# A change to a kernel

A Trainium2 kernel in Tile for eight cores. Each change is traced through the code before it is run; then its result is given, and at the end why.

## The inputs

From the reference program:

~~~python
kernel_name = 'mk_prb_d1_jaxref_r4_0041d0'
~~~

The reference program's inputs, by name, type and shape, before any split over the cores:

~~~text
L0_attn_x: bfloat16 [4, 2048, 256]
L0_attn_w_q: bfloat16 [256, 256]
L0_attn_w_k: bfloat16 [256, 256]
L0_attn_w_v: bfloat16 [256, 256]
L0_attn_w_o: bfloat16 [256, 256]
L0_ffn_weight: bfloat16 [256, 256]
L0_ffn_bias: bfloat16 [256]
L0_ffn_delta_w: bfloat16 [256, 8]
L0_ffn_delta_act: bfloat16 [1]
~~~

## The kernel

This version passes the check below.

~~~python
import math
import concourse.bass as bass
import concourse.tile as tile
from concourse import mybir
F32 = mybir.dt.float32
BF16 = mybir.dt.bfloat16
I16 = mybir.dt.int16
I32 = mybir.dt.int32
ALU = mybir.AluOpType
ACTF = mybir.ActivationFunctionType
AX = mybir.AxisListType
N_CORES = 8
HEADS, HD, D = 16, 16, 256
OWN = 1024
NKT = 16
NPAIR = 8
LN2 = math.log(2.0)
QSCALE = 0.25 * 128.0 / LN2
EXP_SCALE = LN2 / 128.0
MARGIN = 70.0
SHIFTS = (0, 43, 85)
Y_BIAS = 16045.7606
D_KTS = (1, 4, 7, 10, 13)
GROUPS5 = (((0, 2), 1), ((3, 5), 4), ((6, 8), 7), ((9, 11), 10), ((12, 14, 15), 13))
def input_shard_spec():
    return {"L0_attn_x": (("core_a", "core_b"), None, None)}
def kernel(tc, ins, outs):
    nc = tc.nc
    out = outs[0]
    xf = ins["L0_attn_x"][:, :, :].flatten_outer_dims()
    pid = nc.sync.partition_id()
    cst = tc.alloc_tile_pool(name="cst", bufs=1)
    wrk = tc.alloc_tile_pool(name="wrk", bufs=3)
    pp = tc.alloc_tile_pool(name="pp", bufs=11)
    pd = tc.alloc_tile_pool(name="pd", bufs=4)
    ps_a = tc.alloc_tile_pool(name="ps_a", bufs=2, space=bass.MemoryType.PSUM)
    ps_d = tc.alloc_tile_pool(name="ps_d", bufs=3, space=bass.MemoryType.PSUM)
    ps_o = tc.alloc_tile_pool(name="ps_o", bufs=1, space=bass.MemoryType.PSUM)
    pools = [ps_o, ps_d, ps_a, pd, pp, wrk, cst]
    def misc_ps(shape, dtype=F32):
        return ps_d.tile(shape, dtype, tag="d", name="misc")
    def big_ps(shape):
        return ps_a.tile(shape, F32, tag="a", name="big")
    x_sb = cst.tile([128, 16, D], BF16, name="x_sb")
    own0 = nc.sync.snap((pid % 2) * OWN)
    oth0 = nc.sync.snap(OWN - (pid % 2) * OWN)
    for g in range(4):
        base = own0 if g < 2 else oth0
        rows = xf[bass.ds(base + (g % 2) * 512, 512), :]
        nc.sync.dma_start(
            out=x_sb[:, g * 4 : g * 4 + 4, :],
            in_=rows.rearrange("(t p) d -> p t d", p=128),
        )
    wraw = {}
    for nm in ("w_k", "w_q", "w_v", "w_o"):
        t = cst.tile([128, 2, D], BF16, name=nm)
        nc.scalar.dma_start(out=t[:], in_=ins["L0_attn_" + nm][:, :].rearrange("(c p) i -> p c i", p=128))
        wraw[nm] = t
    nc.scalar.preload_act_table_set("natural_log_exp_and_others")
    wf_raw = cst.tile([128, 2, D], BF16, name="wf_raw")
    nc.sync.dma_start(out=wf_raw[:], in_=ins["L0_ffn_weight"][:, :].rearrange("(c p) i -> p c i", p=128))
    dw = cst.tile([128, 2, 8], BF16, name="dw")
    nc.sync.dma_start(out=dw[:], in_=ins["L0_ffn_delta_w"][:, :].rearrange("(c p) i -> p c i", p=128))
    bias_sb = cst.tile([1, D], BF16, name="bias_sb")
    nc.sync.dma_start(out=bias_sb[:], in_=ins["L0_ffn_bias"][:].rearrange("(a i) -> a i", a=1))
    da = cst.tile([128, 1], BF16, name="da")
    nc.sync.dma_start(out=da[:], in_=ins["L0_ffn_delta_act"][:].rearrange("(a i) -> a i", a=1).to_broadcast([128, 1]))
    ones_f = cst.tile([128, 128], F32, name="ones_f")
    nc.vector.memset(ones_f[:], 1.0)
    id_f = cst.tile([128, 128], F32, name="id_f")
    ident = cst.tile([128, 128], BF16, name="ident")
    for dst in (ident, id_f):
        nc.gpsimd.affine_select(out=dst[:], in_=ones_f[:], compare_op=ALU.is_equal, fill=0.0, base=0,
                                pattern=[[-1, 128]], channel_multiplier=1)
    eps_t = cst.tile([128, 1], F32, name="eps_t")
    nc.vector.memset(eps_t[:], 1e-5)
    tiny_t = cst.tile([128, 1], F32, name="tiny_t")
    nc.vector.memset(tiny_t[:], 1e-18)
    wqt = cst.tile([128, 2, HEADS, 32], BF16, name="wqt")
    wkt = cst.tile([128, 2, HEADS, 32], BF16, name="wkt")
    e_k = cst.tile([128, 1], F32, name="e_k")
    ones512 = cst.tile([1, 128], BF16, name="ones512")
    v_sb = cst.tile([128, NKT, HEADS, 32], BF16, name="v_sb")
    cpl = cst.tile([128, 8, HEADS, 32], BF16, name="cpl")
    sel = cst.tile([128, 2, 17], BF16, name="sel")
    nc.vector.memset(cpl[:], 0.0)
    nc.vector.memset(v_sb[:, :, :, 16:32], 1.0)
    nc.gpsimd.memset(wkt[:], 0.0)
    nc.gpsimd.memset(wqt[:], 0.0)
    nc.gpsimd.memset(ones512[:], 1.0)
    for j in range(2):
        nc.gpsimd.tensor_add(sel[:, j, :], ident[:, 32 * j : 32 * j + 17],
                             ident[:, 64 + 32 * j : 64 + 32 * j + 17])
    mv = cst.tile([128, 16, 2], F32, name="mv")
    rstd = cst.tile([128, 16], F32, name="rstd")
    nbias = cst.tile([128, 16], F32, name="nbias")
    xt = cst.tile([128, 2, 2048], BF16, name="xt")
    def bn(g):
        for t in range(4 * g, 4 * g + 4):
            st = wrk.tile([128, 6], F32, tag="bn", name="st")
            nc.vector.bn_stats(st[:], x_sb[:, t, :])
            nc.vector.bn_aggr(mv[:, t, :], st[:])
    xns = {}
    def normalize(g):
        sl = slice(4 * g, 4 * g + 4)
        lnv = wrk.tile([128, 4], F32, tag="lnv", name="lnv")
        nc.scalar.activation(lnv[:], mv[:, sl, 1], ACTF.Ln, bias=eps_t[:])
        nc.scalar.activation(rstd[:, sl], lnv[:], ACTF.Exp, scale=-0.5)
        nc.vector.scalar_tensor_tensor(nbias[:, sl], mv[:, sl, 0], -1.0, rstd[:, sl], op0=ALU.mult, op1=ALU.mult)
        xns[g] = wrk.tile([128, 4, D], BF16, tag="xn", name="xn_bf", bufs=2)
        for t in range(4 * g, 4 * g + 4):
            eng = nc.vector if t % 4 < 3 else nc.gpsimd
            eng.tensor_scalar(xns[g][:, t - 4 * g, :], x_sb[:, t, :], rstd[:, t : t + 1], nbias[:, t : t + 1],
                              op0=ALU.mult, op1=ALU.add)
    def transpose_x(g):
        tp = misc_ps([128, 2, 512], BF16)
        for i in range(4):
            for fc in range(2):
                nc.tensor.transpose(tp[:, fc, i * 128 : (i + 1) * 128],
                                    xns[g][:, i, fc * 128 : (fc + 1) * 128], ident[:])
        nc.scalar.copy(xt[:, :, g * 512 : (g + 1) * 512], tp[:])
    def transpose_w(src):
        tp = misc_ps([128, 2, D], BF16)
        for fc in range(2):
            for c in range(2):
                nc.tensor.transpose(tp[:, fc, c * 128 : (c + 1) * 128], src[:, c, fc * 128 : (fc + 1) * 128], ident[:])
        return tp
    def simple_t(nm):
        t = cst.tile([128, 2, D], BF16, name=nm + "t")
        nc.scalar.copy(t[:], transpose_w(wraw[nm])[:])
        return t
    def pad_heads(dst, src):
        for fc in range(2):
            nc.gpsimd.tensor_copy(dst[:, fc, :, 0:16], src[:, fc, :].rearrange("p (h d) -> p h d", h=HEADS))
    k2 = cst.tile([128, 16, HEADS], F32, name="k2")
    q2 = cst.tile([128, 8, HEADS], F32, name="q2")
    def norms2(wt, t2, dst):
        ps = misc_ps([128, 2, D])
        for i in range(2):
            t = 2 * t2 + i
            for fc in range(2):
                nc.tensor.matmul(ps[:, i, :], lhsT=xt[:, fc, t * 128 : (t + 1) * 128], rhs=wt[:, fc, :],
                                 start=fc == 0, stop=fc == 1)
        sq = wrk.tile([128, 2, D], F32, tag="sq", name="sq", bufs=4)
        nc.scalar.activation(sq[:], ps[:], ACTF.Square)
        return lambda: nc.vector.tensor_reduce(dst, sq[:].rearrange("p t (h d) -> p t h d", h=HEADS), axis=AX.X,
                                               op=ALU.add)
    def norms_k(t2):
        return norms2(wkf, t2, k2[:, 2 * t2 : 2 * t2 + 2, :])
    def norms_q(t2):
        return norms2(wqf, t2, q2[:, 2 * t2 : 2 * t2 + 2, :])
    lnk = cst.tile([128, HEADS], F32, name="lnk")
    lnq = cst.tile([128, 8, HEADS], F32, name="lnq")
    def shifts():
        kmx = cst.tile([128, HEADS], F32, name="kmx")
        nc.vector.tensor_reduce(kmx[:], k2[:].rearrange("p t h -> p h t"), axis=AX.X, op=ALU.max)
        tp = misc_ps([16, 128])
        yield
        nc.tensor.transpose(tp[:], kmx[:], id_f[:])
        km1 = cst.tile([16, 1], F32, name="km1")
        nc.vector.tensor_reduce(km1[:], tp[:], axis=AX.X, op=ALU.max)
        kd = cst.tile([16, 16], F32, name="kd")
        nc.vector.tensor_scalar_mul(kd[:], id_f[0:16, 0:16], km1[:])
        kb = misc_ps([128, 16])
        nc.tensor.matmul(kb[:], lhsT=ones_f[0:16, :], rhs=kd[:], start=True, stop=True)
        yield
        nc.scalar.activation(lnk[:], kb[:], ACTF.Ln, bias=tiny_t[:])
        nc.vector.tensor_add(lnq[:], lnq[:], lnk[:].unsqueeze(1).to_broadcast([128, 8, HEADS]))
        nc.scalar.activation(lnq[:], lnq[:], ACTF.Exp, scale=0.5)
        nc.vector.tensor_scalar(cpl[:, :, :, 16], lnq[:], -1.0, 4.0 * MARGIN, op0=ALU.mult, op1=ALU.add)
    qts, kts = [], []
    for p in range(NPAIR):
        qts.append(cst.tile([128, OWN], BF16, name=f"qt{p}"))
        kts.append(cst.tile([128, OWN], BF16, name=f"kt{p}"))
    xt_kt = xt[:].rearrange("p f (a b t) -> p f a b t", b=2, t=128)
    def proj_k_mm(ps, p, m):
        for fc in range(2):
            for c in range(2):
                nc.tensor.matmul(ps[64 * c : 64 * c + 64, :],
                                 lhsT=wkt[:, fc, 2 * p : 2 * p + 2, :].rearrange("p h d -> p (h d)"),
                                 rhs=xt_kt[:, fc, 4 * m : 4 * m + 4, c, :], start=fc == 0, stop=fc == 1)
    def proj_k_copy(eng, dst, src):
        if eng == "act":
            nc.scalar.activation(dst, src, ACTF.Identity, bias=e_k[:])
        else:
            nc.vector.tensor_scalar_add(dst, src, e_k[:])
    def proj_k(p, eng):
        ps = big_ps([128, 2, 512])
        for m in range(2):
            proj_k_mm(ps[:, m, :], p, m)
        proj_k_copy(eng, kts[p][:], ps[:].rearrange("p a b -> p (a b)"))
    def proj_k_half(p, m):
        ps = misc_ps([128, 512])
        proj_k_mm(ps, p, m)
        proj_k_copy("dve", kts[p][:, m * 512 : (m + 1) * 512], ps[:])
    def proj_q(p, qb, eng):
        ps = misc_ps([128, 512])
        for fc in range(2):
            for c in range(2):
                o = ps[64 * c : 64 * c + 64, :]
                nc.tensor.matmul(o, lhsT=wqt[:, fc, 2 * p : 2 * p + 2, :].rearrange("p h d -> p (h d)"),
                                 rhs=xt[:, fc, qb * 512 : (qb + 1) * 512], start=fc == 0, stop=fc == 1)
            if fc == 1:
                continue
            for t in range(4):
                for c in range(2):
                    o = ps[64 * c : 64 * c + 64, :]
                    nc.tensor.matmul(o[:, t * 128 : (t + 1) * 128],
                                     lhsT=cpl[:, qb * 4 + t, 2 * p : 2 * p + 2, :].rearrange("p h d -> p (h d)"),
                                     rhs=ident[:], start=False, stop=False)
            yield
        dst = qts[p][:, qb * 512 : (qb + 1) * 512]
        if eng == "act":
            nc.scalar.mul(dst, ps[:], QSCALE)
        else:
            nc.vector.tensor_scalar_mul(dst, ps[:], QSCALE)
        yield
    def proj_v(k4):
        ps = big_ps([128, 4, D])
        for i in range(4):
            kt = 4 * k4 + i
            for fc in range(2):
                nc.tensor.matmul(ps[:, i, :], lhsT=xt[:, fc, kt * 128 : (kt + 1) * 128], rhs=wvt[:, fc, :],
                                 start=fc == 0, stop=fc == 1)
        src = ps[:].rearrange("p k (h d) -> p (k h) d", h=HEADS)
        dst = v_sb[:, 4 * k4 : 4 * k4 + 4, :, 0:16].rearrange("p k h d -> p (k h) d")
        nc.scalar.copy(dst, src)
    v_x = cst.tile([128, len(D_KTS), 2, HEADS, 32], BF16, name="v_x")
    def scaled_v(i):
        for z in range(2):
            nc.gpsimd.tensor_scalar(v_x[:, i, z, :, :], v_sb[:, D_KTS[i], :, :], 2.0 ** (-SHIFTS[z + 1] / 128.0), 0.0,
                                    op0=ALU.mult, op1=ALU.add)
    E = mybir.EngineType
    region = tc.manual_schedule(engines={E.PE, E.Activation, E.DVE})
    region.__enter__()
    bn(0)
    wkf = simple_t("w_k")
    wqf = simple_t("w_q")
    pad_heads(wkt, wkf)
    pad_heads(wqt, wqf)
    normalize(0)
    bn(1)
    wvt = simple_t("w_v")
    transpose_x(0)
    normalize(1)
    reds = [norms_k(0), norms_q(0), norms_k(1), norms_q(1)]
    bn(2)
    transpose_x(1)
    for f in reds:
        f()
    normalize(2)
    reds = [norms_k(2), norms_q(2), norms_k(3), norms_q(3)]
    bn(3)
    transpose_x(2)
    proj_v(0)
    for f in reds:
        f()
    normalize(3)
    reds = [norms_k(4), norms_k(5)]
    proj_v(1)
    transpose_x(3)
    for f in reds:
        f()
    nc.scalar.activation(lnq[:], q2[:], ACTF.Ln, bias=tiny_t[:])
    nc.vector.tensor_reduce(e_k[:], id_f[:, 16:128:32], axis=AX.X, op=ALU.add)
    for f in [norms_k(6), norms_k(7)]:
        f()
    sh = shifts()
    next(sh)
    proj_k(0, "act")
    next(sh)
    proj_v(2)
    for _ in sh:
        pass
    for _ in proj_q(0, 0, "dve"):
        pass
    proj_v(3)
    proj_k(1, "dve")
    proj_k(2, "act")
    for i in range(len(D_KTS)):
        scaled_v(i)
    wot = simple_t("w_o")
    def fp4_quant(xs, dst_q, n):
        mg = wrk.tile([128, n], I32, tag="mg", name="mg", bufs=1)
        nc.vector.tensor_single_scalar(mg[:], xs.bitcast(I32), 0x7F800000, op=ALU.bitwise_and)
        mgf = wrk.tile([128, n], F32, tag="mgf", name="mgf", bufs=1)
        nc.vector.tensor_scalar(mgf[:], mg[:].bitcast(F32), 1.0, 1.5 * 2.0**22, op0=ALU.max, op1=ALU.mult)
        nc.gpsimd.tensor_add(xs, xs, mgf[:])
        nc.gpsimd.tensor_sub(dst_q, xs, mgf[:])
        yield
        yield
    def block_scale(src3, nb, scale_out, inv_out, fac):
        am = wrk.tile([128, nb], F32, tag="am", name="am")
        nc.vector.tensor_reduce(am[:], src3, axis=AX.X, op=ALU.max, apply_absolute_value=True)
        nc.vector.tensor_scalar_max(am[:], am[:], 1e-30)
        ei = wrk.tile([128, nb], I32, tag="ei", name="ei")
        nc.vector.tensor_single_scalar(ei[:], am[:].bitcast(I32), 0x7F800000, op=ALU.bitwise_and)
        nc.vector.tensor_scalar_mul(scale_out, ei[:].bitcast(F32), 0.25)
        sf = wrk.tile([128, nb], F32, tag="sf", name="sf")
        if fac is None:
            nc.vector.tensor_copy(sf[:], scale_out)
        elif fac.shape[-1] == 1:
            nc.vector.tensor_scalar_mul(sf[:], scale_out, fac)
        else:
            nc.vector.tensor_mul(sf[:], scale_out, fac)
        nc.vector.reciprocal(inv_out, sf[:])
        return sf
    def exp2_tanh(dst, src, n):
        a = wrk.tile([128, n], F32, tag="et", name="et")
        nc.scalar.activation(a[:], src, ACTF.Exp, scale=8.0)
        nc.vector.tensor_scalar_add(a[:], a[:], 1.0)
        nc.vector.reciprocal(a[:], a[:])
        nc.vector.tensor_scalar(a[:], a[:], -LN2, 0.5 * LN2, op0=ALU.mult, op1=ALU.add)
        nc.scalar.activation(dst, a[:], ACTF.Exp)
    fac_a = cst.tile([128, 1], F32, name="fac_a")
    exp2_tanh(fac_a[:], da[:], 1)
    fac_w = cst.tile([128, 16], F32, name="fac_w")
    exp2_tanh(fac_w[:], dw[:].rearrange("p c b -> p (c b)"), 16)
    wfq = cst.tile([128, 2, D], BF16, name="wfq")
    wft = cst.tile([128, 2, D], BF16, name="wft")
    def ffn_weight():
        n = 2 * D
        w32 = wrk.tile([128, n], F32, tag="xs", name="w32", bufs=2)
        src3 = wf_raw[:].rearrange("p c (b k) -> p (c b) k", k=32)
        sc = wrk.tile([128, 16], F32, tag="sc", name="sc")
        inv = wrk.tile([128, 16], F32, tag="inv", name="inv")
        sf = block_scale(src3, 16, sc[:], inv[:], fac_w[:])
        nc.vector.tensor_scalar_mul(sf[:], sf[:], fac_a[:])
        w3 = w32[:].rearrange("p (b k) -> p b k", k=32)
        nc.gpsimd.tensor_mul(w3, src3, inv[:].unsqueeze(2).to_broadcast([128, 16, 32]))
        yield
        yield
        yield
        nc.vector.tensor_scalar(w32[:], w32[:], 6.0, -6.0, op0=ALU.min, op1=ALU.max)
        q = wrk.tile([128, n], F32, tag="q", name="q", bufs=2)
        yield from fp4_quant(w32[:], q[:], n)
        nc.gpsimd.tensor_mul(wfq[:].rearrange("p c (b k) -> p (c b) k", k=32), q[:].rearrange("p (b k) -> p b k", k=32),
                             sf[:].unsqueeze(2).to_broadcast([128, 16, 32]))
        yield
        yield
        yield
        nc.vector.tensor_copy(wft[:], transpose_w(wfq)[:])
        yield
    xq_t = cst.tile([128, 2, OWN], BF16, name="xq_t")
    def ffn_act(t2):
        n = 2 * D
        xs = wrk.tile([128, n], F32, tag="xs", name="xs", bufs=2)
        for i in range(2):
            t = 2 * t2 + i
            nc.gpsimd.tensor_scalar(xs[:, i * D : (i + 1) * D], x_sb[:, t, :], rstd[:, t : t + 1], nbias[:, t : t + 1],
                                    op0=ALU.mult, op1=ALU.add)
        yield
        x3 = xs[:].rearrange("p (b k) -> p b k", k=32)
        sc = wrk.tile([128, 16], F32, tag="sc", name="sc")
        inv = wrk.tile([128, 16], F32, tag="inv", name="inv")
        block_scale(x3, 16, sc[:], inv[:], fac_a[:])
        nc.gpsimd.tensor_mul(x3, x3, inv[:].unsqueeze(2).to_broadcast([128, 16, 32]))
        yield
        yield
        yield
        nc.vector.tensor_scalar(xs[:], xs[:], 6.0, -6.0, op0=ALU.min, op1=ALU.max)
        q = wrk.tile([128, n], F32, tag="q", name="q", bufs=2)
        yield from fp4_quant(xs[:], q[:], n)
        xq = wrk.tile([128, n], BF16, tag="xq", name="xq", bufs=2)
        nc.gpsimd.tensor_mul(xq[:].rearrange("p (b k) -> p b k", k=32), q[:].rearrange("p (b k) -> p b k", k=32),
                             sc[:].unsqueeze(2).to_broadcast([128, 16, 32]))
        yield
        yield
        tp = misc_ps([128, 2, D], BF16)
        for fc in range(2):
            for i in range(2):
                nc.tensor.transpose(tp[:, fc, i * 128 : (i + 1) * 128],
                                    xq[:, i * D + fc * 128 : i * D + (fc + 1) * 128], ident[:])
        nc.vector.tensor_copy(xq_t[:, :, t2 * D : (t2 + 1) * D], tp[:])
        yield
    recips = cst.tile([128, 16, 4, 2], F32, name="recips")
    lsum = cst.tile([128, 16, 4, 2], F32, name="lsum")
    attn = [cst.tile([128, 4, D], BF16, name=f"attn{qb}") for qb in range(2)]
    def qk(ps_ap, qb, p, kt, j):
        c, i = kt % 2, kt // 2
        r = slice(64 * c + 32 * j, 64 * c + 32 * j + 32)
        nc.tensor.matmul(ps_ap, lhsT=kts[p][r, i * 128 : (i + 1) * 128],
                         rhs=qts[p][r, qb * 512 : (qb + 1) * 512], start=True, stop=True)
    class Group:
        def __init__(self, qb, p, akts, dkt, first, last):
            self.qb, self.p, self.akts, self.dkt, self.first, self.last = qb, p, akts, dkt, first, last
            self.pa, self.pd = [], None
    groups = []
    for b in range(16):
        gl = GROUPS5
        for gi, (ak, dk) in enumerate(gl):
            groups.append(Group(b // NPAIR, b % NPAIR, ak, dk, gi == 0, gi == len(gl) - 1))
    steps = [(g, a) for g in range(len(groups)) for a in range(len(groups[g].akts))]
    a_ps, d_ps = {}, {}
    o_tiles = {}
    def emit_qk_a(s):
        g, a = steps[s]
        G = groups[g]
        t = ps_a.tile([128, 2, 512], F32, tag="a", name="s_a")
        a_ps[s] = t
        for j in range(2):
            qk(t[:, j, :], G.qb, G.p, G.akts[a], j)
        if a < 2:
            t = ps_d.tile([128, 512], F32, tag="d", name="s_d")
            d_ps[s] = t
            qk(t[:], G.qb, G.p, G.dkt, a)
    def emit_exp(s):
        g, a = steps[s]
        G = groups[g]
        pt = pp.tile([128, 2, 512], BF16, tag="p", name="pt")
        nc.scalar.activation(pt[:], a_ps.pop(s)[:], ACTF.Exp, scale=EXP_SCALE)
        blk = G.qb * NPAIR + G.p
        pv_queue.append((s + 1, blk, v_sb[:, G.akts[a]], pt[:]))
        if a < 2:
            if a == 0:
                G.pd = [pd.tile([128, 2, 512], I16, tag=f"y{z}", name=f"y{z}") for z in range(3)]
            y = G.pd
            nc.vector.tensor_scalar(y[0][:, a, :], d_ps.pop(s)[:], Y_BIAS, 0.0, op0=ALU.add, op1=ALU.max)
            if a == 1:
                nc.vector.tensor_single_scalar(y[1][:], y[0][:], SHIFTS[1], op=ALU.add)
                nc.gpsimd.tensor_scalar(y[2][:], y[0][:], 1.0, float(SHIFTS[2]), op0=ALU.mult, op1=ALU.add)
                d = D_KTS.index(G.dkt)
                for z, lag in enumerate((1, 2, 5)):
                    v = v_sb[:, G.dkt] if z == 0 else v_x[:, d, z - 1]
                    pv_queue.append((s + lag, blk, v, y[z][:].bitcast(BF16)))
    pv_queue = []
    pv_state = {"blk": 0, "done": 0}
    def emit_pv(s):
        blk = pv_state["blk"]
        qb, p = blk // NPAIR, blk % NPAIR
        total = NKT + 2 * len(D_KTS)
        ready = [x for x in pv_queue if x[0] <= s and x[1] == blk]
        n = min(len(ready) // 2 * 2, 4)
        if n < min(4, total - pv_state["done"]):
            return False
        if blk not in o_tiles:
            o_tiles[blk] = ps_o.tile([128, 512], F32, tag="o", name="o_acc")
        o = o_tiles[blk]
        for k, x in enumerate(ready[:n]):
            pv_queue.remove(x)
            c = k % 2
            for j in range(2):
                r = slice(32 * (2 * c + j), 32 * (2 * c + j) + 32)
                nc.tensor.matmul(o[r, :], lhsT=x[2][:, 2 * p + j, :], rhs=x[3][:, j, :],
                                 start=pv_state["done"] < 2, stop=pv_state["done"] >= total - 2)
            pv_state["done"] += 1
        if pv_state["done"] < total:
            return False
        pv_state["blk"], pv_state["done"] = blk + 1, 0
        return True
    def norm_copy(qb, p):
        o = o_tiles.pop(qb * NPAIR + p)
        osb = wrk.tile([128, 512], BF16, tag="osb", name="osb", bufs=2)
        nc.vector.tensor_copy(osb[:], o[:])
        return osb
    def norm_rest(qb, p, osb):
        nt = misc_ps([128, 4, 2, 17])
        for c in range(4):
            nc.tensor.matmul(nt[:, c, :, :].rearrange("p a b -> p (a b)"), lhsT=osb[:, c * 128 : (c + 1) * 128],
                             rhs=sel[:].rearrange("p a b -> p (a b)"), start=True, stop=True)
        rc = recips[:, qb * 8 + p, :, :]
        ls = lsum[:, qb * 8 + p, :, :]
        nc.vector.tensor_scalar_max(ls, nt[:, :, :, 16], 1e-36)
        nc.vector.reciprocal(rc, ls)
        nc.vector.tensor_mul(
            attn[qb][:, :, 2 * p * HD : (2 * p + 2) * HD].rearrange("p c (a b) -> p c a b", a=2),
            nt[:, :, :, 0:16], rc.unsqueeze(3).to_broadcast([128, 4, 2, 16]))
    every = [cst.tile([128, N_CORES, 4, D], BF16, name="every")] * 2
    mine = [cst.tile([128, 4, D], BF16, name=f"mine{qb}") for qb in range(2)]
    out_v = out[:, :, :].flatten_outer_dims().rearrange("(r q c p) d -> q p r c d", r=N_CORES, q=2, c=4, p=128)
    def out_tile(qb, c):
        tp = misc_ps([128, 2, 128], BF16)
        for fc in range(2):
            nc.tensor.transpose(tp[:, fc, :], attn[qb][:, c, fc * 128 : (fc + 1) * 128], ident[:])
        at = wrk.tile([128, 2, 128], BF16, tag="at", name="at")
        nc.vector.tensor_copy(at[:], tp[:])
        yield
        tok = slice((qb * 4 + c) * 128, (qb * 4 + c + 1) * 128)
        ps = misc_ps([128, D])
        for fc in range(2):
            nc.tensor.matmul(ps[:], lhsT=xq_t[:, fc, tok], rhs=wft[:, fc, :], start=fc == 0, stop=False)
        nc.tensor.matmul(ps[:], lhsT=ones512[:], rhs=bias_sb[:], start=False, stop=False)
        for fc in range(2):
            nc.tensor.matmul(ps[:], lhsT=at[:, fc, :], rhs=wot[:, fc, :], start=False, stop=fc == 1)
        nc.vector.tensor_add(mine[qb][:, c, :], ps[:], x_sb[:, qb * 4 + c, :])
        yield
    def send(qb):
        with tc.collective(replica_groups=[list(range(N_CORES))], shared_outs=[every[qb][:]], sems=1) as cc:
            (recv,) = cc.sems
            inc = cc.remote_dma_broadcast_einops(
                every[qb][:].rearrange("p r c d -> p r (c d)"), mine[qb][:].rearrange("p c d -> p (c d)"),
                remote_sem=recv, repeat="R p f -> S p R f")
            cc.wait_inc(recv, inc, acquire=[every[qb][:]])
        for r in range(N_CORES):
            nc.sync.dma_start(out=out_v[qb][:, r, :, :], in_=every[qb][:, r, :, :])
    norm_done = [False]
    def side_work():
        for p in range(3, NPAIR):
            for m in range(2):
                proj_k_half(p, m)
                yield
        yield from ffn_weight()
        for t2 in range(4):
            yield from ffn_act(t2)
        while not norm_done[0]:
            yield
        for c in range(4):
            yield from out_tile(0, c)
            yield
        send(0)
        while True:
            yield
    side = side_work()
    ns = len(steps)
    if True:
        emit_qk_a(0)
        proj = None
        finished = None
        for s in range(ns + 8):
            if s + 1 < ns:
                emit_qk_a(s + 1)
            if s < ns:
                emit_exp(s)
            if finished is not None:
                blk, s0, osb = finished
                qb, p = blk // NPAIR, blk % NPAIR
                if s == s0 + 1:
                    finished = (blk, s0, norm_copy(qb, p))
                    continue
                if s == s0 + 3:
                    norm_rest(qb, p, osb)
                    norm_done[0] = blk >= NPAIR - 1
                    finished = None
            before = len(pv_queue)
            if emit_pv(s):
                finished = (pv_state["blk"] - 1, s, None)
            if s >= ns:
                continue
            g, a = steps[s]
            blk = groups[g].qb * NPAIR + groups[g].p
            if groups[g].first and a == 0 and blk < 15:
                proj = proj_q((blk + 1) % NPAIR, (blk + 1) // NPAIR, "dve")
            if proj is not None and len(pv_queue) == before:
                if next(proj, "end") == "end":
                    proj = None
            elif finished is None:
                next(side)
        assert not pv_queue and finished is None
        for c in range(4):
            for _ in out_tile(1, c):
                pass
    region.__exit__(None, None, None)
    send(1)
    for pl in pools:
        pl.release()
~~~

## The check

Each version is built for the chip and then run in the instruction-level simulator with its race detector on. The run must end, and the outputs must be finite and agree with the reference within bounds. A version can fail by a data race, a semaphore race, a deadlock, NaN or inf, wrong values, a read of memory that it has not written, or a refusal by the build. The simulator fills memory that was never written with NaN and refuses most reads of bytes that still belong to an earlier tile. Tile gives a tile its slot at its first write; tiles of one tag take their slots in the order in which the code first writes them, while other ready work may be reordered; a deadlock over slots is found when the kernel is built. The race detector takes semaphore waits and drains, with what follows from them, as order. Queue order serves between TensorE's matmuls and transposes, except in the row-tile case below; on another engine it does not order a compute instruction's write after an earlier compute instruction's read, whatever the distance. It also counts as data races, when nothing orders them, two engines on one PSUM bank and 32-partition quadrant, reads included; two matmuls from different row tiles of one tiling mode into one bank and quadrant; and two Pool instructions in which different Q7 cores both read or both write the same 16 partitions, the cores being counted from each operand's start partition. A wait on an engine's compute instruction covers its earlier compute instructions. Most reads of SBUF or PSUM bytes last written under another tensor's name are refused, padding included.

## Change 1, to the kernel above

~~~diff
--- before.py
+++ after.py
@@ -20,8 +20,8 @@
 MARGIN = 70.0
 SHIFTS = (0, 43, 85)
 Y_BIAS = 16045.7606
-D_KTS = (1, 4, 7, 10, 13)
-GROUPS5 = (((0, 2), 1), ((3, 5), 4), ((6, 8), 7), ((9, 11), 10), ((12, 14, 15), 13))
+D_HALVES = (((0, 0),), ((1, 1),), ((0, 0),), ((1, 0), (1, 1)), ((0, 1),), ((1, 0),), ((0, 1),), ((1, 0), (1, 1)))
+D_LIST = [(2 * i + c, j) for i, g in enumerate(D_HALVES) for c, j in g]
 def input_shard_spec():
     return {"L0_attn_x": (("core_a", "core_b"), None, None)}
 def kernel(tc, ins, outs):
@@ -31,10 +31,10 @@
     pid = nc.sync.partition_id()
     cst = tc.alloc_tile_pool(name="cst", bufs=1)
     wrk = tc.alloc_tile_pool(name="wrk", bufs=3)
-    pp = tc.alloc_tile_pool(name="pp", bufs=11)
+    pp = tc.alloc_tile_pool(name="pp", bufs=20)
     pd = tc.alloc_tile_pool(name="pd", bufs=4)
-    ps_a = tc.alloc_tile_pool(name="ps_a", bufs=2, space=bass.MemoryType.PSUM)
-    ps_d = tc.alloc_tile_pool(name="ps_d", bufs=3, space=bass.MemoryType.PSUM)
+    ps_a = tc.alloc_tile_pool(name="ps_a", bufs=5, space=bass.MemoryType.PSUM)
+    ps_d = tc.alloc_tile_pool(name="ps_d", bufs=2, space=bass.MemoryType.PSUM)
     ps_o = tc.alloc_tile_pool(name="ps_o", bufs=1, space=bass.MemoryType.PSUM)
     pools = [ps_o, ps_d, ps_a, pd, pp, wrk, cst]
     def misc_ps(shape, dtype=F32):
@@ -84,10 +84,10 @@
     cpl = cst.tile([128, 8, HEADS, 32], BF16, name="cpl")
     sel = cst.tile([128, 2, 17], BF16, name="sel")
     nc.vector.memset(cpl[:], 0.0)
-    nc.vector.memset(v_sb[:, :, :, 16:32], 1.0)
     nc.gpsimd.memset(wkt[:], 0.0)
     nc.gpsimd.memset(wqt[:], 0.0)
     nc.gpsimd.memset(ones512[:], 1.0)
+    nc.gpsimd.memset(v_sb[:, :, :, 16:32], 1.0)
     for j in range(2):
         nc.gpsimd.tensor_add(sel[:, j, :], ident[:, 32 * j : 32 * j + 17],
                              ident[:, 64 + 32 * j : 64 + 32 * j + 17])
@@ -96,10 +96,12 @@
     nbias = cst.tile([128, 16], F32, name="nbias")
     xt = cst.tile([128, 2, 2048], BF16, name="xt")
     def bn(g):
+        sts = []
         for t in range(4 * g, 4 * g + 4):
-            st = wrk.tile([128, 6], F32, tag="bn", name="st")
-            nc.vector.bn_stats(st[:], x_sb[:, t, :])
-            nc.vector.bn_aggr(mv[:, t, :], st[:])
+            sts.append(wrk.tile([128, 6], F32, tag="bn", name="st", bufs=8))
+            nc.vector.bn_stats(sts[-1][:], x_sb[:, t, :])
+        for t in range(4):
+            nc.vector.bn_aggr(mv[:, 4 * g + t, :], sts[t][:])
     xns = {}
     def normalize(g):
         sl = slice(4 * g, 4 * g + 4)
@@ -184,15 +186,10 @@
             nc.scalar.activation(dst, src, ACTF.Identity, bias=e_k[:])
         else:
             nc.vector.tensor_scalar_add(dst, src, e_k[:])
-    def proj_k(p, eng):
-        ps = big_ps([128, 2, 512])
-        for m in range(2):
-            proj_k_mm(ps[:, m, :], p, m)
-        proj_k_copy(eng, kts[p][:], ps[:].rearrange("p a b -> p (a b)"))
-    def proj_k_half(p, m):
-        ps = misc_ps([128, 512])
+    def proj_k_half(p, m, eng="dve", early=False):
+        ps = big_ps([128, 512]) if early else misc_ps([128, 512])
         proj_k_mm(ps, p, m)
-        proj_k_copy("dve", kts[p][:, m * 512 : (m + 1) * 512], ps[:])
+        proj_k_copy(eng, kts[p][:, m * 512 : (m + 1) * 512], ps[:])
     def proj_q(p, qb, eng):
         ps = misc_ps([128, 512])
         for fc in range(2):
@@ -208,27 +205,32 @@
                     nc.tensor.matmul(o[:, t * 128 : (t + 1) * 128],
                                      lhsT=cpl[:, qb * 4 + t, 2 * p : 2 * p + 2, :].rearrange("p h d -> p (h d)"),
                                      rhs=ident[:], start=False, stop=False)
-            yield
+            if fc == 0:
+                yield
         dst = qts[p][:, qb * 512 : (qb + 1) * 512]
         if eng == "act":
             nc.scalar.mul(dst, ps[:], QSCALE)
         else:
             nc.vector.tensor_scalar_mul(dst, ps[:], QSCALE)
         yield
-    def proj_v(k4):
-        ps = big_ps([128, 4, D])
-        for i in range(4):
-            kt = 4 * k4 + i
+    def proj_v(k2, eng):
+        ps = big_ps([128, 2, D])
+        for i in range(2):
+            kt = 2 * k2 + i
             for fc in range(2):
                 nc.tensor.matmul(ps[:, i, :], lhsT=xt[:, fc, kt * 128 : (kt + 1) * 128], rhs=wvt[:, fc, :],
                                  start=fc == 0, stop=fc == 1)
         src = ps[:].rearrange("p k (h d) -> p (k h) d", h=HEADS)
-        dst = v_sb[:, 4 * k4 : 4 * k4 + 4, :, 0:16].rearrange("p k h d -> p (k h) d")
-        nc.scalar.copy(dst, src)
-    v_x = cst.tile([128, len(D_KTS), 2, HEADS, 32], BF16, name="v_x")
+        dst = v_sb[:, 2 * k2 : 2 * k2 + 2, :, 0:16].rearrange("p k h d -> p (k h) d")
+        if eng == "act":
+            nc.scalar.copy(dst, src)
+        else:
+            nc.vector.tensor_copy(dst, src)
+    v_x = cst.tile([128, len(D_LIST), 2, NPAIR, 32], BF16, name="v_x")
     def scaled_v(i):
+        kt, j = D_LIST[i]
         for z in range(2):
-            nc.gpsimd.tensor_scalar(v_x[:, i, z, :, :], v_sb[:, D_KTS[i], :, :], 2.0 ** (-SHIFTS[z + 1] / 128.0), 0.0,
+            nc.gpsimd.tensor_scalar(v_x[:, i, z, :, :], v_sb[:, kt, j : HEADS : 2, :], 2.0 ** (-SHIFTS[z + 1] / 128.0), 0.0,
                                     op0=ALU.mult, op1=ALU.add)
     E = mybir.EngineType
     region = tc.manual_schedule(engines={E.PE, E.Activation, E.DVE})
@@ -252,12 +254,14 @@
     reds = [norms_k(2), norms_q(2), norms_k(3), norms_q(3)]
     bn(3)
     transpose_x(2)
-    proj_v(0)
+    proj_v(0, "act")
+    proj_v(1, "act")
     for f in reds:
         f()
     normalize(3)
     reds = [norms_k(4), norms_k(5)]
-    proj_v(1)
+    proj_v(2, "act")
+    proj_v(3, "act")
     transpose_x(3)
     for f in reds:
         f()
@@ -267,17 +271,22 @@
         f()
     sh = shifts()
     next(sh)
-    proj_k(0, "act")
+    proj_k_half(0, 0, "act", True)
+    proj_k_half(0, 1, "act", True)
     next(sh)
-    proj_v(2)
+    proj_v(4, "dve")
     for _ in sh:
         pass
     for _ in proj_q(0, 0, "dve"):
         pass
-    proj_v(3)
-    proj_k(1, "dve")
-    proj_k(2, "act")
-    for i in range(len(D_KTS)):
+    proj_v(5, "act")
+    proj_k_half(1, 0, "dve", True)
+    proj_v(6, "act")
+    proj_k_half(1, 1, "act", True)
+    proj_v(7, "dve")
+    proj_k_half(2, 0, "act", True)
+    proj_k_half(2, 1, "dve", True)
+    for i in range(len(D_LIST)):
         scaled_v(i)
     wot = simple_t("w_o")
     def fp4_quant(xs, dst_q, n):
@@ -338,7 +347,7 @@
                              sf[:].unsqueeze(2).to_broadcast([128, 16, 32]))
         yield
         yield
-        yield
+        yield True
         nc.vector.tensor_copy(wft[:], transpose_w(wfq)[:])
         yield
     xq_t = cst.tile([128, 2, OWN], BF16, name="xq_t")
@@ -365,7 +374,7 @@
         nc.gpsimd.tensor_mul(xq[:].rearrange("p (b k) -> p b k", k=32), q[:].rearrange("p (b k) -> p b k", k=32),
                              sc[:].unsqueeze(2).to_broadcast([128, 16, 32]))
         yield
-        yield
+        yield True
         tp = misc_ps([128, 2, D], BF16)
         for fc in range(2):
             for i in range(2):
@@ -381,72 +390,81 @@
         r = slice(64 * c + 32 * j, 64 * c + 32 * j + 32)
         nc.tensor.matmul(ps_ap, lhsT=kts[p][r, i * 128 : (i + 1) * 128],
                          rhs=qts[p][r, qb * 512 : (qb + 1) * 512], start=True, stop=True)
-    class Group:
-        def __init__(self, qb, p, akts, dkt, first, last):
-            self.qb, self.p, self.akts, self.dkt, self.first, self.last = qb, p, akts, dkt, first, last
-            self.pa, self.pd = [], None
-    groups = []
-    for b in range(16):
-        gl = GROUPS5
-        for gi, (ak, dk) in enumerate(gl):
-            groups.append(Group(b // NPAIR, b % NPAIR, ak, dk, gi == 0, gi == len(gl) - 1))
-    steps = [(g, a) for g in range(len(groups)) for a in range(len(groups[g].akts))]
+    groups = [(b, i) for b in range(16) for i in range(NKT // 2)]
     a_ps, d_ps = {}, {}
     o_tiles = {}
-    def emit_qk_a(s):
-        g, a = steps[s]
-        G = groups[g]
-        t = ps_a.tile([128, 2, 512], F32, tag="a", name="s_a")
-        a_ps[s] = t
-        for j in range(2):
-            qk(t[:, j, :], G.qb, G.p, G.akts[a], j)
-        if a < 2:
+    pv_queue = []
+    pv_state = {"blk": 0, "done": [0, 0]}
+    PV_TOTAL = [sum(3 if (kt, j) in D_LIST else 1 for kt in range(NKT)) for j in range(2)]
+    d_state = {"n": 0}
+    def emit_qk(g):
+        b, i = groups[g]
+        qb, p = b // NPAIR, b % NPAIR
+        halves = [(2 * i + c, j) for c in range(2) for j in range(2)]
+        a_ps[g], d_ps[g] = [], []
+        for h in [h for h in halves if h not in D_LIST]:
+            t = ps_a.tile([128, 512], F32, tag="a", name="s_a")
+            qk(t[:], qb, p, *h)
+            a_ps[g].append((h, t))
+        for h in [h for h in halves if h in D_LIST]:
             t = ps_d.tile([128, 512], F32, tag="d", name="s_d")
-            d_ps[s] = t
-            qk(t[:], G.qb, G.p, G.dkt, a)
-    def emit_exp(s):
-        g, a = steps[s]
-        G = groups[g]
-        pt = pp.tile([128, 2, 512], BF16, tag="p", name="pt")
-        nc.scalar.activation(pt[:], a_ps.pop(s)[:], ACTF.Exp, scale=EXP_SCALE)
-        blk = G.qb * NPAIR + G.p
-        pv_queue.append((s + 1, blk, v_sb[:, G.akts[a]], pt[:]))
-        if a < 2:
-            if a == 0:
-                G.pd = [pd.tile([128, 2, 512], I16, tag=f"y{z}", name=f"y{z}") for z in range(3)]
-            y = G.pd
-            nc.vector.tensor_scalar(y[0][:, a, :], d_ps.pop(s)[:], Y_BIAS, 0.0, op0=ALU.add, op1=ALU.max)
-            if a == 1:
+            qk(t[:], qb, p, *h)
+            d_ps[g].append((h, t))
+    def emit_exp(g):
+        b, i = groups[g]
+        p = b % NPAIR
+        for (kt, j), t in a_ps.pop(g):
+            pt = pp.tile([128, 512], BF16, tag="p", name="pt")
+            nc.scalar.activation(pt[:], t[:], ACTF.Exp, scale=EXP_SCALE)
+            pv_queue.append((g + 1, b, j, v_sb[:, kt, 2 * p + j, :], pt[:]))
+        for h, t in d_ps.pop(g):
+            n = d_state["n"]
+            d_state["n"] += 1
+            if n % 2 == 0:
+                d_state["y"] = [pd.tile([128, 2, 512], I16, tag=f"y{z}", name=f"y{z}") for z in range(3)]
+                d_state["h"] = []
+            y = d_state["y"]
+            d_state["h"].append(h)
+            nc.vector.tensor_scalar(y[0][:, n % 2, :], t[:], Y_BIAS, 0.0, op0=ALU.add, op1=ALU.max)
+            if n % 2 == 1:
                 nc.vector.tensor_single_scalar(y[1][:], y[0][:], SHIFTS[1], op=ALU.add)
                 nc.gpsimd.tensor_scalar(y[2][:], y[0][:], 1.0, float(SHIFTS[2]), op0=ALU.mult, op1=ALU.add)
-                d = D_KTS.index(G.dkt)
-                for z, lag in enumerate((1, 2, 5)):
-                    v = v_sb[:, G.dkt] if z == 0 else v_x[:, d, z - 1]
-                    pv_queue.append((s + lag, blk, v, y[z][:].bitcast(BF16)))
-    pv_queue = []
-    pv_state = {"blk": 0, "done": 0}
-    def emit_pv(s):
+                for z, lag in enumerate((1, 2, 3)):
+                    for k, (kt, j) in enumerate(d_state["h"]):
+                        v = v_sb[:, kt, 2 * p + j, :] if z == 0 else v_x[:, D_LIST.index((kt, j)), z - 1, p, :]
+                        pv_queue.append((g + lag, b, j, v, y[z][:, k, :].bitcast(BF16)))
+    def emit_pv(g):
         blk = pv_state["blk"]
-        qb, p = blk // NPAIR, blk % NPAIR
-        total = NKT + 2 * len(D_KTS)
-        ready = [x for x in pv_queue if x[0] <= s and x[1] == blk]
-        n = min(len(ready) // 2 * 2, 4)
-        if n < min(4, total - pv_state["done"]):
+        done = pv_state["done"]
+        ready = [[x for x in pv_queue if x[0] <= g and x[1] == blk and x[2] == j] for j in range(2)]
+        take = []
+        for j in range(2):
+            n = len(ready[j])
+            if done[j] + n < PV_TOTAL[j]:
+                n = n // 2 * 2
+            take.append(n)
+        finishing = all(done[j] + take[j] == PV_TOTAL[j] for j in range(2))
+        if not finishing:
+            n = min(take[0], take[1], 4)
+            take = [min(n, PV_TOTAL[j] - 2 - done[j]) // 2 * 2 for j in range(2)]
+        if take[0] + take[1] == 0:
             return False
         if blk not in o_tiles:
             o_tiles[blk] = ps_o.tile([128, 512], F32, tag="o", name="o_acc")
         o = o_tiles[blk]
-        for k, x in enumerate(ready[:n]):
-            pv_queue.remove(x)
-            c = k % 2
+        for k in range(max(take)):
             for j in range(2):
+                if k >= take[j]:
+                    continue
+                x = ready[j][k]
+                pv_queue.remove(x)
+                c = done[j] % 2
                 r = slice(32 * (2 * c + j), 32 * (2 * c + j) + 32)
-                nc.tensor.matmul(o[r, :], lhsT=x[2][:, 2 * p + j, :], rhs=x[3][:, j, :],
-                                 start=pv_state["done"] < 2, stop=pv_state["done"] >= total - 2)
-            pv_state["done"] += 1
-        if pv_state["done"] < total:
+                nc.tensor.matmul(o[r, :], lhsT=x[3], rhs=x[4], start=done[j] < 2, stop=done[j] >= PV_TOTAL[j] - 2)
+                done[j] += 1
+        if not finishing:
             return False
-        pv_state["blk"], pv_state["done"] = blk + 1, 0
+        pv_state["blk"], pv_state["done"] = blk + 1, [0, 0]
         return True
     def norm_copy(qb, p):
         o = o_tiles.pop(qb * NPAIR + p)
@@ -495,56 +513,62 @@
             nc.sync.dma_start(out=out_v[qb][:, r, :, :], in_=every[qb][:, r, :, :])
     norm_done = [False]
     def side_work():
+        yield True
         for p in range(3, NPAIR):
             for m in range(2):
                 proj_k_half(p, m)
-                yield
+                yield (p, m) != (NPAIR - 1, 1)
         yield from ffn_weight()
         for t2 in range(4):
             yield from ffn_act(t2)
         while not norm_done[0]:
             yield
+        yield True
         for c in range(4):
-            yield from out_tile(0, c)
-            yield
+            for _ in out_tile(0, c):
+                yield True
         send(0)
         while True:
             yield
     side = side_work()
-    ns = len(steps)
+    ng = len(groups)
     if True:
-        emit_qk_a(0)
+        emit_qk(0)
         proj = None
         finished = None
-        for s in range(ns + 8):
-            if s + 1 < ns:
-                emit_qk_a(s + 1)
-            if s < ns:
-                emit_exp(s)
-            if finished is not None:
-                blk, s0, osb = finished
-                qb, p = blk // NPAIR, blk % NPAIR
-                if s == s0 + 1:
-                    finished = (blk, s0, norm_copy(qb, p))
-                    continue
-                if s == s0 + 3:
-                    norm_rest(qb, p, osb)
-                    norm_done[0] = blk >= NPAIR - 1
-                    finished = None
-            before = len(pv_queue)
-            if emit_pv(s):
-                finished = (pv_state["blk"] - 1, s, None)
-            if s >= ns:
+        takes_bank = next(side)
+        for g in range(ng + 8):
+            if g + 1 < ng:
+                emit_qk(g + 1)
+            if g < ng:
+                emit_exp(g)
+            free = g + 1 >= ng or len(d_ps[g + 1]) < 2
+            copied = False
+            if finished is not None and finished[1] is None:
+                b = finished[0]
+                finished = (b, norm_copy(b // NPAIR, b % NPAIR))
+                copied = True
+            elif finished is not None and free and proj is None:
+                b, osb = finished
+                norm_rest(b // NPAIR, b % NPAIR, osb)
+                norm_done[0] = b >= NPAIR - 1
+                finished = None
+                free = False
+            if finished is None or finished[1] is not None:
+                if emit_pv(g):
+                    assert finished is None
+                    finished = (pv_state["blk"] - 1, None)
+            if g >= ng:
                 continue
-            g, a = steps[s]
-            blk = groups[g].qb * NPAIR + groups[g].p
-            if groups[g].first and a == 0 and blk < 15:
-                proj = proj_q((blk + 1) % NPAIR, (blk + 1) // NPAIR, "dve")
-            if proj is not None and len(pv_queue) == before:
+            b, i = groups[g]
+            if i == 0 and b < 15:
+                proj = proj_q((b + 1) % NPAIR, (b + 1) // NPAIR, "dve")
+            if proj is not None and free:
                 if next(proj, "end") == "end":
                     proj = None
-            elif finished is None:
-                next(side)
+                free = False
+            if (free or not takes_bank) and not copied:
+                takes_bank = next(side)
         assert not pv_queue and finished is None
         for c in range(4):
             for _ in out_tile(1, c):
~~~

### Trace

1. The hunks in order.
 - Constants: `D_HALVES`/`D_LIST` replace `D_KTS`/`GROUPS5`.
 - Pools: `pp` 11 to 20, `ps_a` 2 to 5, `ps_d` 3 to 2.
 - The memset of `v_sb[..., 16:32]` moves from vector to gpsimd.
 - `bn`: four `st` tiles, `bufs=8`, stats before aggr.
 - `proj_k` becomes `proj_k_half` with `early`, tag `a` or `d`.
 - `proj_q`: conditional yield. `proj_v`: two key tiles, on ACT or DVE.
 - `v_x` becomes `[128, 10, 2, 8, 32]`; `scaled_v` works per half.
 - Setup calls are reordered; some yields become `yield True`.
 - Attention: `emit_qk`, `emit_exp` and `emit_pv` work per (kt, j) half.
 - `side_work` and the main loop use `free`, `takes_bank` and `copied`.

2. Space. Every tag `a` tile is now 2 KiB: `[128, 512]` F32 or `[128, 2, 256]` F32. PSUM is 5 + 2 + 1 = 8 banks, exactly what the Trainium skill's PSUM page gives. SBUF: `pp` goes from 11×2 KiB to 20×1 KiB, `v_x` stays 10240 B, `bn` grows by a few small slots. No space fault.

3. `D_LIST` by hand: (0,0), (3,1), (4,0), (7,0), (7,1), (8,1), (11,0), (12,1), (15,0), (15,1). Each j has five, so `PV_TOTAL` = 16 + 10 = 26 for both. Ten per block is even, so y pairs never cross a block and `p` is right when a pair completes. Pairs complete at i = 1, 3, 4, 6, 7. `scaled_v` reads heads `j : HEADS : 2`, entry p being head 2p+j, which is what `v_x[:, idx, z-1, p, :]` needs.

4. Is anything in `v_sb` read unwritten? Columns 16:32 come from the gpsimd memset, 0:16 from `proj_v(0..7)`, covering kt 0 to 15. Each call follows the `transpose_x` it needs: tiles 0–3, 4–7, then 8–15 after `transpose_x(3)`. `scaled_v` comes after all. The readers are tracked on the same named tile, so both writers precede them. The memset is SBUF only, legal on Pool.

5. `bn`: each group's aggr reads four tiles written just before it; eight slots hold two groups. `e_k` is reduced before the first `proj_k_half`. The `proj_q` edit is inert, since `continue` already skipped the yield for fc = 1.

6. `emit_pv` in a later block, t counted from its first group. Ready arrivals (j0, j1): t1 (1,2), t2 (3,2), t3 (2,3), t4 (4,2), t5 (4,3), t6 (3,4), t7 (3,4), t8 (3,3), t9 (2,2), t10 (1,1); sums 26 and 26. The previous block finishes at t = 2, so this one starts at t = 3: takes are 4 each at t3 to t7 (done 20), 2 at t8, 2 at t9 (done 24), and 2 at t10 finishing. Each (c, j) pair owns quadrant 2c+j; `start=done[j] < 2` sets the first flag once per quadrant, which the PSUM page's per-quadrant zero region allows. `done` stays equal and even between calls.

7. Can `finished` be overwritten? A block finishes at i = 2 of the next, `norm_copy` at i = 3, `norm_rest` at i = 4 provided `proj is None`. `proj` runs at i = 0 and 1; i = 2 is not free because group 3 has two d tiles; "end" comes at i = 3. So `norm_rest` runs at i = 4, well before the next finish. The tail: finish at g = 130, copy 131, rest 132, inside `ng + 8` = 136.

8. Are `kts` ready? Side calls that need a bank: block 0 at i = 4, 5, 7 gives (3,0), (3,1), (4,0). Later blocks give i = 5 and 7: block 1 (4,1), (5,0); block 2 (5,1), (6,0); block 3 (6,1), (7,0); block 4 (7,1). Block 3's first `emit_qk` is at g = 23 and block 7's at g = 55, both after their writes.

9. Does `send(0)` happen before g = 128? `ffn_weight` takes nine calls, from block 4 i = 6 to block 5 i = 7. The four `ffn_act` runs end at block 7 i = 5, block 8 i = 7, block 10 i = 5 and block 11 i = 7, seven calls a block with waits at the `yield True` places. Block 12 i = 0 reaches the `yield True`. Out segments then take i = 5 and 7 of blocks 12, 13, 14: six. Block 15 has no `proj`, so i = 0 and 1 give the last two, and i = 5 (g = 125) calls `send(0)`. Tight, yet met.

10. Tag `a` has five slots but `emit_qk(g + 1)` may bring live tiles to six before `emit_exp(g)` is written. Is that a cycle? PE stalls on the sixth until ACT runs the first exp of group g, which needs only matmuls already earlier on PE, and a `pt` slot. Live `pt` tiles peak near 11 to 13 of 20, and any release comes from PV matmuls written in an earlier step. No cycle.

11. Tag `d` has two slots, shared with misc. Group 2 to 3: d(2) plus two new ones is three; PE waits for the DVE `tensor_scalar` of d(2), which follows only DVE work fed by earlier PE work. The y slot it may need: at most three pairs are live of four, released by earlier PV. With `proj` open from i = 0 to 1, d(1) and `proj` fill both slots; d(2) waits for the DVE read of d(1), which no queued DVE instruction blocks.

12. The real danger is a misc tile while both slots hold d tiles of group g+1: its DVE reader would stand before the `tensor_scalar` that frees a slot. `free` is false when `d_ps[g + 1]` has two, and is cleared after `norm_rest` or `proj`. Unflagged side segments must not use misc: `ffn_weight` and `ffn_act` transposes come straight after `yield True`, every out segment too, and after (7,1) the next segment is block scaling. At i = 0 a flagged segment is excluded because `proj` cleared `free`. No misc escapes.

13. PSUM races. `qk` uses four row tiles, but each half has its own bank, and a bank is reused only after its ACT or DVE reader, which waited on the older matmul; row tiles never meet in one bank unordered. `o_acc` is rewritten only after `norm_copy`, written before the next `emit_pv`.

14. Weighing: nothing found fails on every schedule. The riskiest new access is the two-slot `d` tag shared with misc, closed by `free = g + 1 >= ng or len(d_ps[g + 1]) < 2` with the `yield True` flags; second is six `a` tiles over five slots, closed by exp needing only earlier matmuls. A residual risk is slot handling in the builder. The forecast is a pass.

Verdict before the run: it passes the check (chance of passing: 77 in 100).

### Result

The version passed the check.

## Why change 1 passed

A near version deadlocked:

~~~text
concourse.bass_interp.DeadlockException: Deadlock detected!
Tile misc_797 (needed by I-798, InstMatmult from kernel.py::181) is waiting for a slot of tag 'd' of pool 'ps_d' (bufs=2); all of that tag's slots are held by s_d_776, s_d_778.
If the tiles on a line above must be live at the same time, raise bufs= for their tag or give some of them another tag.
Core 0, ins I-799, InstMatmult from kernel.py::181 deadlocked waiting for instruction I-798, InstMatmult from kernel.py::181 to start in instruction I-799
Core 0, ins I-800, InstMatmult from kernel.py::181 deadlocked waiting for instruction I-798, InstMatmult from kernel.py::181 to start in instruction I-800
[cut]
~~~

From that version to this one (the hunks that bear on the fault; 4 others are left out):

~~~diff
--- before.py
+++ after.py
@@ -513,8 +514,9 @@
     norm_done = [False]
     def side_work():
+        yield True
         for p in range(3, NPAIR):
             for m in range(2):
                 proj_k_half(p, m)
-                yield
+                yield (p, m) != (NPAIR - 1, 1)
         yield from ffn_weight()
         for t2 in range(4):
@@ -534,4 +537,5 @@
         proj = None
         finished = None
+        takes_bank = next(side)
         for g in range(ng + 8):
             if g + 1 < ng:
@@ -539,15 +543,20 @@
             if g < ng:
                 emit_exp(g)
-            if finished is not None and finished[2] is None:
-                b, g0, _ = finished
-                finished = (b, g0, norm_copy(b // NPAIR, b % NPAIR))
-            elif finished is not None:
-                b, g0, osb = finished
+            free = g + 1 >= ng or len(d_ps[g + 1]) < 2
+            copied = False
+            if finished is not None and finished[1] is None:
+                b = finished[0]
+                finished = (b, norm_copy(b // NPAIR, b % NPAIR))
+                copied = True
+            elif finished is not None and free and proj is None:
+                b, osb = finished
                 norm_rest(b // NPAIR, b % NPAIR, osb)
                 norm_done[0] = b >= NPAIR - 1
                 finished = None
-            if finished is None or finished[2] is not None:
+                free = False
+            if finished is None or finished[1] is not None:
                 if emit_pv(g):
-                    finished = (pv_state["blk"] - 1, g, None)
+                    assert finished is None
+                    finished = (pv_state["blk"] - 1, None)
             if g >= ng:
                 continue
@@ -555,9 +564,10 @@
             if i == 0 and b < 15:
                 proj = proj_q((b + 1) % NPAIR, (b + 1) // NPAIR, "dve")
-            if proj is not None:
+            if proj is not None and free:
                 if next(proj, "end") == "end":
                     proj = None
-            else:
-                next(side)
+                free = False
+            if (free or not takes_bank) and not copied:
+                takes_bank = next(side)
         assert not pv_queue and finished is None
         for c in range(4):
~~~

The place that could most easily have broken is tag `d`: two slots now serve both the `s_d` score tiles and every `misc` tile. `emit_qk(g + 1)` is emitted first, so when group g+1 has two approximated halves (i = 3 and i = 7) both slots are taken. Their readers, the `tensor_scalar` into `y[0]`, are emitted only one trip later.

A `misc` matmul emitted in between stalls TensorE. Its DVE reader stands ahead of the `tensor_scalar` that would free a slot. `free = g + 1 >= ng or len(d_ps[g + 1]) < 2` and `if (free or not takes_bank) and not copied` prevent this, with the flags that `side_work` yields.

The near version called `next(side)` whenever no `proj` was open. Its message shows that cycle: `misc_797`, needed by a matmul, waits while `s_d_776` and `s_d_778` hold both slots. Counting lines, that matmul is the one in `proj_k_mm`. The trip is likely i = 6 of block 0, the fourth side call, made after both d tiles of i = 7. The deciding rule comes from the message and the code: a slot returns only after its tile's readers. The build found the cycle, so no program reached a chip.

The trace in hindsight. The forecast was right. Step 12 decided it: it found the misc-behind-two-d-tiles order and the lines that exclude it, which is the near version's fault.

One false statement, in step 12: "At i=0 a flagged segment is excluded because `proj` cleared `free`". That holds for blocks 0 to 14. Block 15 opens no `proj`, so its i = 0 runs the seventh out segment, as step 9 itself counts. It is safe because group i = 1 has only one d tile.

The recounts agree elsewhere: 26 per j, the takes of step 6, at most three live y pairs, `send(0)` called at g = 125, copy at 131 and rest at 132. Step 14's doubt about slot handling in the builder is settled by the pass.

To carry over. When PSUM slots of a tag shared by prefetched tiles and helper tiles are cut in a `manual_schedule` region, count, at each point where a helper tile is first written, the prefetched tiles whose readers are emitted only later; a free slot must remain if the helper's reader stands ahead of those readers on the same listed engine.
